# A change to a kernel

A Trainium2 kernel in raw Bass. Each change is traced through the code before it is run; then its result is given, and at the end why.

## The inputs

From the reference program:

~~~python
kernel_name = 'mk_cond_seq_d2_seqx_r2_cb07d2'
~~~

The reference program's inputs, by name, type and shape:

~~~text
x: float32 [32, 128, 512]
cond_2048: float32 [32, 1024]
mask_BxS_ik0: int32 [32, 128]
mask_BxSx1_fk1: float32 [32, 128, 1]
L0_cond_norm_scale: float32 [512]
L0_cond_norm_bias: float32 [512]
L0_cond_Wq: float32 [512, 512]
L0_cond_bq: float32 [512]
L0_cond_Wk: float32 [512, 512]
L0_cond_bk: float32 [512]
L0_cond_Wv: float32 [512, 512]
L0_cond_bv: float32 [512]
L0_cond_film_emb_W: float32 [1024, 1024]
L0_cond_film_emb_b: float32 [1024]
L0_cond_film_norm_scale: float32 [512]
L0_cond_film_norm_bias: float32 [512]
L0_cond_film_out_W: float32 [512, 512]
L0_cond_film_out_b: float32 [512]
L1_cond_ln_w: float32 [512]
L1_cond_ln_b: float32 [512]
L1_cond_Wq: float32 [512, 512]
L1_cond_bq: float32 [512]
L1_cond_Wk: float32 [512, 512]
L1_cond_bk: float32 [512]
L1_cond_Wv: float32 [512, 512]
L1_cond_bv: float32 [512]
L1_cond_W_emb: float32 [1024, 1024]
L1_cond_b_emb: float32 [1024]
L1_cond_ln2_w: float32 [512]
L1_cond_ln2_b: float32 [512]
L1_cond_W_out: float32 [512, 512]
L1_cond_b_out: float32 [512]
~~~

## The kernel

This version passes the check below. Parts that the changes do not touch are left out, as marked.

~~~python
from contextlib import ExitStack
import concourse.bass as bass
from concourse import mybir
F32 = mybir.dt.float32
F32R = mybir.dt.float32r
I32 = mybir.dt.int32
ALU = mybir.AluOpType
ACT = mybir.ActivationFunctionType
AX = mybir.AxisListType
P = 128
VECTORS = ["norm_scale", "norm_bias", "bk", "film_scale", "film_bias", "film_b"]
MATS = ["k", "v", "q", "o"]
EPS = 1e-5
BIG = 2.0 ** 127
HUGE = 3.0e38
def build_blocks(nc, x, cond, mask0, mask1, weights, film_w, vec_rows, bias_rows, out):
    B, T, D = x.shape
    E = cond.shape[1]
    C = D // P
    EC = E // P
    NT = 2 * B
    PAIR = 2 * T
    Q = P // 32
    HEAD = [D // 16, D // 8]
    NSTEP = NT
    VROWS = vec_rows.shape[0] // 2
    assert T == P and C == 4 and E == 2 * D
# ... lines 28 to 33 left out
    with ctx:
        def sb(name, shape, dt=F32):
            return ctx.enter_context(nc.sbuf_tensor(name, shape, dt))
        def sem(name):
            return ctx.enter_context(nc.semaphore(name))
        X = sb("X", [P, B, D])
        WH = [sb(f"WH_{m}", [P, C, D], F32R) for m in MATS]
        WL = [sb(f"WL_{m}", [P, C, D], F32R) for m in MATS]
        STAGE = sb("STAGE", [P, C, D])
# ... lines 43 to 49 stand in the diff
        KT = sb("KT", [P, Q, 2, 4, 32])
        EK = sb("EK", [P, Q, 2, 2, 2, 32])
        SQ = [sb(f"SQ{n}", [P, D]) for n in range(2)]
        VV = sb("VV", [P, 3, D])
        EQ = sb("EQ", [P, D])
        ATT = sb("ATT", [P, 2, 2 * (P + Q)])
        YN = sb("YN", [P, D])
# ... lines 57 to 61 left out
        MB = [sb(f"MB{n}", [P, PAIR]) for n in range(2)]
        ident = sb("ident", [P, P])
        VALID = [sb(f"VALID{l}", [P, B]) for l in range(2)]
        CT = sb("CT", [P, EC, B])
        G = sb("G", [P, C, B])
        U = sb("U", [P, C, B])
        FA = [sb(f"FA{l}", [P, C, B]) for l in range(2)]
        FC = [sb(f"FC{l}", [P, C, B]) for l in range(2)]
        VC = sb("VC", [P, 2 * VROWS])
        CP = sb("CP", [P, D])
        FOLD = sb("FOLD", [P, B])
        half = sb("half", [P, 1])
        RING = 8
        BNX, BNY = sb("BNX", [P, 6]), sb("BNY", [P, 6])
        MVX = sb("MVX", [P, RING, 2])
# ... lines 77 to 90 left out
        XD = nc.dram_tensor("x_turned", [2, P, Q, 2 * C * 32], F32, kind="Internal").ap()
        KD = nc.dram_tensor("k_turned", [2, P, Q, 2 * C * 32], F32, kind="Internal").ap()
# ... lines 93 to 95 left out
        CTH = [Z[0:B, :], EQ[0:B, :]]
        MI = SQ[1][0:B, 0:T].bitcast(I32)
        MF = SQ[1][0:B, T:2 * T]
        MT = SQ[1][0:B, 2 * T:3 * T]
        STAGES = [STAGE, X[:, 8:12, :], X[:, 12:16, :]] + [STAGE] * 5
        FQ = 2 * D // 4
        FILM0 = X[:, 16:32, :].rearrange("p (k h) n -> p k (h n)", h=2)
        FILM1 = STAGE[:, :, :].rearrange("p c (h n) -> p (c h) n", h=2)
# ... lines 104 to 110 stand in the diff
        low_w = [[sem(f"low_w{n}_{c}") for c in range(C)] for n in range(8)]
        ld_film = [sem(f"ld_film{n}") for n in range(6)]
        ld_vec, ld_mask, ld_cond = sem("ld_vec"), sem("ld_mask"), sem("ld_cond")
        ld_bias = [sem(f"ld_bias{n}") for n in range(6)]
# ... lines 115 to 121 left out
        pe_tq, pe_ty, pe_a = sem("pe_tq"), sem("pe_ty"), sem("pe_a")
        pe_att, pe_y, pe_film = sem("pe_att"), sem("pe_y"), sem("pe_film")
# ... lines 124 to 126 left out
        act_v, act_hh, act_xf, act_xh = sem("act_v"), sem("act_hh"), sem("act_xf"), sem("act_xh")
# ... lines 128 to 133 left out
        dve_xn, dve_xl, dve_x = sem("dve_xn"), sem("dve_xl"), sem("dve_x")
# ... lines 135 to 139 left out
        def vec(l, name, c0=0, n=C):
            r = l * VROWS + row_of[name] + c0
            return VC[:, r:r + n]
        def x_load_of(tile):
            return next(n for n, (a, k) in enumerate(XLOADS) if a <= tile < a + k)
        FILM_STEPS = [(0, 0, D), (0, D, D)] + [(1, n * FQ, FQ) for n in range(4)]
        FILM_SLOTS = [1, 2, 6, 9, 12, 15]
        FIRST = 2
        def placed(g):
            return 16 * Q * (g // 2 + 1)
        def placed_x(g):
            return 16 * Q * ((g - FIRST) // 2 + 1)
        def wait_x_low(eng, m):
            if m > 0:
                eng.wait_ge(dve_xl, min(m, 2 * FIRST))
            if m > 2 * FIRST:
                eng.wait_ge(pool_xl, m - 2 * FIRST)
        def stats_at(s):
# ... lines 158 to 168 stand in the diff
        DRAIN = [("add_x", t0 - 1), ("queries", t2), ("norm_y", t0), ("turn", t1), ("attention", t1), ("heads", t1),
                 ("turn_y", t0), ("turn", t2), ("film", t0), ("mix", t1), ("y", t1), ("attention", t2), ("heads", t2),
                 ("h", t0), ("norm_y", t1), ("mix", t2), ("turn_y", t1), ("film", t1), ("h_low", t0), ("output", t0),
                 ("y", t2), ("h", t1), ("norm_y", t2), ("turn_y", t2), ("film", t2), ("h_low", t1), ("output", t1),
                 ("add_x", t0), ("h", t2), ("add_x", t1), ("h_low", t2), ("output", t2), ("add_x", t2)]
        def bank_out(o):
            return {t1: B_K, t2: B_Q}.get(o, B_VO)
# ... lines 176 to 180 left out
        def low_on_pool(w):
            return [c for c in range(C) if c not in LOW_ON_DVE[w]]
        def split_low(eng, w, chunks):
            for c in chunks:
                wait_weights(eng, w, c)
                eng.wait_ge(act_w, C * w + c + 1)
                eng.tensor_tensor(WL[w % 4][:, c, :], STAGES[w][:, c, :], WH[w % 4][:, c, :].bitcast(F32),
                                  ALU.subtract).then_inc(low_w[w][c], 1)
        def load_mask(eng, g):
            l, r = divmod(g, B // 2)
            src = (mask0, mask1)[l].rearrange("(g t) n -> g (t n)", t=2)[r:r + 1]
            dst = MB[g % 2][:, :].bitcast(I32) if l == 0 else MB[g % 2][:, :]
            eng.dma_start(dst, src.partition_broadcast(P)).then_inc(ld_mb[g % 2], 16)
        block = ctx.enter_context(nc.Block())
        @block.sync
        def _(eng):
            def load_x(n):
                a, k = XLOADS[n]
                eng.dma_start(X[:, a:a + k, :], x[a:a + k].rearrange("b t d -> t b d")).then_inc(ld_x[n], 16)
            def load_w(w):
                src = weights[w // 4][w % 4].rearrange("(c p) n -> p c n", p=P)
                if w < 4:
                    eng.dma_start(STAGES[w][:, :, :], src).then_inc(ld_w[w], 16)
                else:
                    for c in range(C):
                        if w > 4:
                            eng.wait_ge(low_w[w - 1][c], 1)
                        eng.dma_start(STAGE[:, c, :], src[:, c, :]).then_inc(ld_wc[w - 4][c], 16)
            def load_film(n):
                l, a, k = FILM_STEPS[n]
                dst = FILM0[:, :, a:a + k] if l == 0 else FILM1
                eng.dma_start(dst, film_w[l].rearrange("(k p) n -> p k n", p=P)[:, :, a:a + k]).then_inc(ld_film[n], 16)
            def wait_split(w):
                for c in range(C):
                    eng.wait_ge(low_w[w][c], 1)
# ... lines 216 to 218 left out
            def place_x(g):
                n = g - FIRST
                eng.wait_ge(dve_xs, n + 1)
                eng.dma_start(XD[g % 2], XS[:, :, :, :, :].rearrange("p q t c n -> p q (t c n)")).then_inc(st_xd[g % 2], 16)
                eng.wait_ge(st_xd[g % 2], 16 * (n // 2 + 1))
                eng.wait_ge(act_xf, 2 * g)
                src = XD[g % 2].rearrange("(q f) a r -> a f q r", q=Q)
                for fq in range(Q):
                    eng.dma_start(XT[32 * fq:32 * fq + 32, :, :, :, :].rearrange("p q t c n -> p q (t c n)"), src[fq])\
                       .then_inc(ld_xt[g % 2], 16)
            def place_keys(g):
                eng.wait_ge(dve_kt, 2 * g + 2)
                eng.dma_start(KD[g % 2], KT[:, :, :, :, :].rearrange("p q h a n -> p q (h a n)")).then_inc(st_kd[g % 2], 16)
                eng.wait_ge(st_kd[g % 2], 16 * (g // 2 + 1))
                if g > 0:
                    eng.wait_ge(pe_att, 2 * g)
                src = KD[g % 2].rearrange("(f t) a r -> a t f r", f=Q)
                for tq in range(Q):
                    eng.dma_start(EK[32 * tq:32 * tq + 32, :, :, :, :, :].rearrange("p f h t c n -> p f (h t c n)"), src[tq])\
                       .then_inc(ld_ek[g % 2], 16)
            def store(b):
                eng.wait_ge(dve_x, B + b + 1)
                eng.dma_start(out[b], X[:, b, :]).then_inc(st_out, 16)
            load_x(0)
            load_x(1)
            load_w(0)
            load_w(1)
            load_w(2)
            load_x(2)
            for r in range(3):
                eng.dma_start(BB[:, r, :], bias_rows[r:r + 1].partition_broadcast(P)).then_inc(ld_bias[r], 16)
            load_film(0)
            load_x(3)
            load_film(1)
            wait_split(0)
            load_w(3)
            wait_split(1)
            load_x(4)
            wait_split(2)
            load_x(5)
            for s in range(1, NT):
                if s >= B + 4:
                    store(s - B - 4)
# ... lines 262 to 281 stand in the diff
                if s == B:
                    load_second_bias(2, pool_bo)
                    load_w(6)
# ... lines 285 to 294 stand in the diff
        @block.gpsimd
        def _(eng):
            eng.memset(ident[:, :], 0.0).then_inc(pool_own, 1)
            eng.wait_ge(pool_own, 1)
            eng.affine_select(out=ident[:, :], in_=ident[:, :], compare_op=ALU.not_equal, fill=1.0,
# ... lines 300 to 310 left out
            def root_x(n):
                eng.wait_ge(dve_stat, n + 1)
                r = n % RING
                if n - RING >= 2 * FIRST:
                    eng.wait_ge(act_xn, n - RING - 2 * FIRST + 1)
                if n < 2 * FIRST:
                    root(MVX[:, r, 1:2], VEX[:, :], RSX[:, r:r + 1]).then_inc(pool_x, 1)
                else:
                    root(MVX[:, r, 1:2], VEX[:, :], RSX[:, r:r + 1]).then_inc(pool_own, 1)
                    own[0] += 1
                    eng.wait_ge(pool_own, own[0])
                    eng.tensor_scalar(NBX[:, r:r + 1], MVX[:, r, 0:1], RSX[:, r:r + 1], -1.0, ALU.mult, ALU.mult)\
# ... lines 323 to 332 left out
            def add_bo(i):
                l, b = divmod(i, B)
                if i < 2 * FIRST:
                    eng.wait_ge(dve_xn, 2 * (i // 2) + 2)
                else:
                    eng.wait_ge(act_xn, i - 2 * FIRST + 1)
                if b == 0:
                    eng.wait_ge(ld_bias[3 * l + 2], 16)
                eng.tensor_tensor(X[:, b, :], X[:, b, :], BB[:, 2, :], ALU.add).then_inc(pool_bo, 1)
            def queries(i):
                w = HEAD[i // B]
                eng.wait_ge(dve_qm, i + 1)
                sq = SQ[i % 2][:, :].rearrange("p (h n) -> p h n", n=w)
                eng.tensor_tensor(sq, sq, QM[:, 0:D // w].unsqueeze(2).to_broadcast([P, D // w, w]), ALU.subtract)\
                   .then_inc(pool_q, 1)
            def x_low(m):
                g, p = divmod(m, 2)
# ... lines 350 to 356 stand in the diff
                mb = MB[g % 2][:, :]
                if g < B // 2:
                    ins = eng.tensor_scalar(mb, mb.bitcast(I32), 1.0, -BIG, ALU.is_equal, ALU.mult)
                else:
                    ins = eng.tensor_scalar(mb, mb, 1.0, 1.0e6, ALU.subtract, ALU.mult)
                ins.then_inc(pool_mb, 1)
            root_x(0)
            root_x(1)
            mask_of_keys(0)
            split_low(eng, 2, low_on_pool(2))
            root_x(2)
            root_x(3)
# ... lines 369 to 374 stand in the diff
                    root_x(n)
# ... lines 376 to 382 stand in the diff
                for w in SPLIT_END.get(s, []):
                    split_low(eng, w, low_on_pool(w))
            queries(NT - 1)
            root_y(NT - 2)
            root_y(NT - 1)
        @block.scalar
        def _(eng):
# ... lines 390 to 395 left out
            def split_high(w, chunks=range(C)):
                if w in LAST_USE:
                    eng.wait_ge(LAST_USE[w], B)
                for c in chunks:
                    wait_weights(eng, w, c)
                    eng.activation(WH[w % 4][:, c, :], STAGES[w][:, c, :], ACT.Copy).then_inc(act_w, 1)
            def exp_k(i):
                eng.wait_ge(dve_ka, i + 1)
                p = i % 2
                for t in range(2):
                    for cc in range(2):
                        a = 2 * t + cc
                        e = eng.activation(SK[:, p, a, :], SK[:, p, a, :], ACT.Exp, bias=KN[:, t, cc:cc + 1],
                                           accum_out=SE[:, a:a + 1])
                e.then_inc(act_ek, 1)
            def norm_y(o):
                eng.wait_ge(pool_y, o + 1)
                eng.activation(YN[:, :], YN[:, :], ACT.Identity, bias=NBY[:, :], scale=RSY[:, :]).then_inc(act_yn, 1)
            def exp_q(j):
                eng.wait_ge(pe_tq, j + 1)
                eng.wait_ge(pe_y, j)
                eng.activation(EQ[:, :], PS[:, B_TQ, :], ACT.Exp).then_inc(act_eq, 1)
            def film(o):
                l, b = divmod(o, B)
# ... lines 420 to 422 left out
                for c in range(C):
                    z = eng.activation(Z[:, c * P:c * P + P], PS[:, B_TY, c * P:c * P + P], ACT.Identity,
# ... lines 425 to 429 left out
            def values(i):
                l, b = divmod(i, B)
                eng.wait_ge(dve_v, i + 1)
                eng.wait_ge(dve_mask, 1)
                v = VV[:, i % 3, :]
                eng.activation(v, v, ACT.Copy, scale=VALID[l][:, b:b + 1]).then_inc(act_v, 1)
            def heads(j):
                eng.wait_ge(pe_att, j + 1)
                eng.wait_ge(pe_y, j)
                eng.activation(ATT[:, :, Q:Q + 2 * P], PS[:, B_ATT, :].rearrange("p (b n) -> p b n", b=2), ACT.Copy)\
                   .then_inc(act_att, 1)
            def conditioning_sums(n):
                k = FILM_STEPS[n][2]
                eng.wait_ge(pe_film, n + 1)
                eng.wait_ge(pe_fold, n)
                eng.activation(CP[:, 0:k], PS[:, B_Q, 0:k], ACT.Copy).then_inc(act_cp, 1)
            def h_high(o):
                eng.wait_ge(dve_h, o + 1)
                eng.wait_ge(pe_o, o)
                eng.activation(HH[:, :], H[:, :], ACT.Copy).then_inc(act_hh, 1)
            def x_turned(m):
                g, p = divmod(m, 2)
                l = g // (B // 2)
                if g < FIRST:
                    eng.wait_ge(pe_a, m + 1)
                elif p == 0:
# ... lines 456 to 476 stand in the diff
                if g == FIRST:
                    eng.wait_ge(pe_a, 2 * FIRST)
                else:
                    eng.wait_ge(dve_xs, g - FIRST)
                r = n % RING
# ... lines 482 to 490 stand in the diff
                eng.activation(CTH[n], COND[:, n * D:n * D + D], ACT.Tanh, scale=0.5).then_inc(act_cond, 1)
            split_high(2)
            for s in SLOTS:
# ... lines 494 to 519 stand in the diff
                    exp_q(n)
                elif stage == "heads":
                    heads(n)
                elif stage == "norm_y":
# ... lines 524 to 529 left out
        def _(eng):
            def bank(b, a=0, n=512):
                return PS[:, b, a:a + n]
            def split_product(dst, left, right, fresh=None):
# ... lines 534 to 539 stand in the diff
                return mm
# ... lines 541 to 548 stand in the diff
                    f = (2 * p + cc) * P
                    ws = [lambda c: WH[0][:, c, f:f + P], lambda c: WL[0][:, c, f:f + P]]
                    dst = bank(B_K, cc * PAIR, PAIR)
                    mm = split_product(dst, ws, xs, fresh=(4 * l if i % B == 0 and cc == 0 else None))
                mm.then_inc(pe_k, 1)
            def project_x(i, mat, dst, done):
                l, g, t = i // B, i // 2, i % 2
                xs = [lambda c: XH[g % 2][:, c, t * T:t * T + T], lambda c: XL[g % 2][:, c, t * T:t * T + T]]
                ws = [lambda c: WH[mat][:, c, :], lambda c: WL[mat][:, c, :]]
                split_product(dst, xs, ws, fresh=(4 * l + mat if i % B == 0 else None)).then_inc(done, 1)
            def values(i):
                eng.wait_ge(dve_v, i)
                if i >= 4:
                    eng.wait_ge(dve_x, i - 3)
                project_x(i, 1, bank(B_VO), pe_v)
            def queries(i):
                eng.wait_ge(dve_q, i)
                eng.wait_ge(act_cp, sum(s <= i for s in FILM_SLOTS))
                project_x(i, 2, bank(B_Q), pe_q)
            def turn_queries(j):
                eng.wait_ge(pool_q, j + 1)
                eng.wait_ge(act_eq, j)
                for c in range(C):
                    mm = eng.transpose(bank(B_TQ, c * P, P), SQ[j % 2][:, c * P:c * P + P], ident[:, :])
                mm.then_inc(pe_tq, 1)
            def turn_y(o):
                eng.wait_ge(act_yn, o + 1)
                eng.wait_ge(act_z, o)
                eng.wait_ge(dve_film, sum(s < o + 3 for s in FILM_SLOTS))
                for c in range(C):
                    mm = eng.transpose(bank(B_TY, c * P, P), YN[:, c * P:c * P + P], ident[:, :])
                mm.then_inc(pe_ty, 1)
            def attention(j):
# ... lines 582 to 588 left out
                for c in range(C):
                    for f in range(0, P, 32):
# ... lines 591 to 593 left out
                        mm = eng.matmul(PS[f:f + 32, B_ATT, c * P + a:c * P + a + w],
                                        vs if l == 0 else ks, ks if l == 0 else vs,
                                        start=True, stop=True, tile_position=(0, f))
                mm.then_inc(pe_att, 1)
            def mix(j):
# ... lines 599 to 604 stand in the diff
                for c in range(C):
                    mm = eng.matmul(bank(B_Y + c // 2, (c % 2) * W, W), EQ[:, c * P:c * P + P],
                                    ATT[:, c // 2, (c % 2) * W:(c % 2 + 1) * W], start=True, stop=True)
                mm.then_inc(pe_y, 1)
            def output(o):
# ... lines 610 to 612 left out
                eng.wait_ge(dve_v, min(o + 4, NT))
                if o == NT - 3:
                    eng.wait_ge(dve_x, o)
                hs = [lambda c: HH[:, c * P:c * P + P], lambda c: HL[:, c * P:c * P + P]]
# ... lines 617 to 627 stand in the diff
                eng.wait_ge(ld_film[n], 16)
                eng.wait_ge(dve_cond, 2)
                eng.wait_ge(dve_q, FILM_SLOTS[n])
                w = FILM0[:, :, a:a + k] if l == 0 else FILM1
                for c in range(EC):
                    g = c % 4
                    mm = eng.matmul(PS[g * B:(g + 1) * B, B_Q, 0:k], CT[:, c, :], w[:, c, :],
                                    start=(c < 4), stop=(c >= EC - 4), tile_position=(0, g * B))
                mm.then_inc(pe_film, 1)
            def conditioning_fold(n):
                eng.wait_ge(act_cp, n + 1)
                eng.wait_ge(act_z, max(FILM_SLOTS[n] - 2, 0))
                for c in range(FILM_STEPS[n][2] // P):
                    mm = eng.matmul(bank(B_TY, c * B, B), CP[:, c * P:c * P + P], FOLD[:, :], start=True, stop=True)
                mm.then_inc(pe_fold, 1)
            eng.wait_ge(pool_const, 4)
            eng.wait_ge(ld_vec, 16)
            n = 2 * VROWS
            eng.transpose(bank(B_TY, 0, n), VR, ident[0:n, 0:n]).then_inc(pe_vec, 1)
            turn_x(0)
# ... lines 648 to 667 stand in the diff
                        mm = eng.transpose(bank(B_TY, (EC + l) * B, B), MT if l == 0 else MF, ident[0:B, 0:B])
# ... lines 669 to 689 stand in the diff
                elif stage == "attention":
                    attention(n)
                elif stage == "mix":
                    mix(n)
# ... lines 694 to 698 left out
        def _(eng):
            own = [0]
            def then(ins):
                own[0] += 1
                ins.then_inc(dve_own, 1)
                eng.wait_ge(dve_own, own[0])
            def stat_x(n):
                if n < B:
                    if n in [a for a, _ in XLOADS]:
# ... lines 708 to 710 left out
                then(eng.bn_stats(BNX[:, :], X[:, n % B, :]))
                if n >= RING:
                    eng.wait_ge(pool_x, n - RING + 1)
                eng.bn_aggr(MVX[:, n % RING, :], BNX[:, :]).then_inc(dve_stat, 1)
                eng.wait_ge(dve_stat, n + 1)
# ... lines 716 to 726 stand in the diff
                eng.wait_ge(act_xn, 2 * (g - FIRST) + 2)
                if g > FIRST:
                    eng.wait_ge(st_xd[(g - 1) % 2], 16 * ((g - 1 - FIRST) // 2 + 1))
                for t in range(2):
                    ins = eng.transpose(XS[:, :, t, :, :].rearrange("p q c n -> p c q n"),
                                        XN[:, t, :].rearrange("p (c q n) -> p c q n", c=C, q=Q))
                ins.then_inc(dve_xs, 1)
            def x_low(m):
                g, p = divmod(m, 2)
                eng.wait_ge(act_xh, m + 1)
# ... lines 737 to 743 stand in the diff
                eng.wait_ge(pe_k, i + 1)
                eng.wait_ge(pool_mb, g + 1)
                if i >= 2:
                    eng.wait_ge(dve_kt, i - 1)
                sk = SK[:, p, :, :]
                mb = MB[g % 2][:, :].rearrange("p (t n) -> p t n", t=2).unsqueeze(1).to_broadcast([P, 2, 2, T])
                then(eng.tensor_tensor(sk.rearrange("p (t c) n -> p c t n", t=2),
                                       PS[:, B_K, :].rearrange("p (c t n) -> p c t n", c=2, t=2), mb, ALU.add))
                then(eng.tensor_reduce(KM[:, :, :].rearrange("p t c -> p (t c)"), sk, AX.X, ALU.max))
                bk = vec(l, "bk", 2 * p, 2).unsqueeze(1).to_broadcast([P, 2, 2])
                then(eng.tensor_tensor(KB[:, :, :], KM[:, :, :], bk, ALU.add))
                eng.tensor_tensor(KN[:, :, :], bk, KB[:, :, :], ALU.subtract).then_inc(dve_ka, 1)
            def normalise_keys(i):
                eng.wait_ge(act_ek, i + 1)
                sk = SK[:, i % 2, :, :]
                then(eng.reciprocal(RE[:, :], SE[:, :]))
                eng.tensor_tensor(sk, sk, RE[:, :].unsqueeze(2).to_broadcast([P, 4, T]), ALU.mult).then_inc(dve_kn, 1)
            def turn_keys(i):
                g, p = divmod(i, 2)
                sk = SK[:, p, :, :]
                eng.wait_ge(dve_kn, i + 1)
                if p == 0 and g > 0:
                    eng.wait_ge(st_kd[(g - 1) % 2], 16 * ((g - 1) // 2 + 1))
                eng.transpose(KT[:, :, p, :, :].rearrange("p q a n -> p a q n"),
                              sk.rearrange("p a (q n) -> p a q n", q=Q)).then_inc(dve_kt, 1)
            def queries(i):
                w = HEAD[i // B]
                eng.wait_ge(pe_q, i + 1)
                if i % B == 0:
                    eng.wait_ge(ld_bias[3 * (i // B) + 1], 16)
                if i >= 2:
                    eng.wait_ge(pe_tq, i - 1)
                eng.tensor_tensor(SQ[i % 2][:, :], PS[:, B_Q, :], BB[:, 1, :], ALU.add).then_inc(dve_q, 1)
                eng.wait_ge(dve_q, i + 1)
                sq = SQ[i % 2][:, :].rearrange("p (h n) -> p h n", n=w)
                eng.wait_ge(pool_q, i)
                eng.tensor_reduce(QM[:, 0:D // w], sq, AX.X, ALU.max).then_inc(dve_qm, 1)
            def values(i):
                eng.wait_ge(pe_v, i + 1)
                if i % B == 0:
                    eng.wait_ge(ld_bias[3 * (i // B)], 16)
                if i >= 3:
                    eng.wait_ge(pe_att, i - 2)
                eng.tensor_tensor(VV[:, i % 3, :], PS[:, B_VO, :], BB[:, 0, :], ALU.add).then_inc(dve_v, 1)
            def second_ones():
                w = HEAD[1]
                eng.wait_ge(pe_y, B)
                for h in range(P // w):
                    ATT_h = ATT[h * w:(h + 1) * w, :, :]
                    eng.memset(ATT_h[:, :, 2 * h:2 * h + 2], 1.0)
                    ins = eng.memset(ATT_h[:, :, 2 * P + Q + 2 * h:2 * P + Q + 2 * h + 2], 1.0)
                ins.then_inc(dve_ones, 1)
            def zero_attention():
                eng.wait_ge(act_xf, 2 * FIRST)
                eng.memset(PS[:, B_ATT, :], 0.0).then_inc(dve_zero, 1)
            def mixed(j):
                eng.wait_ge(pe_y, j + 1)
                ps = PS[:, B_Y:B_Y + 2, 0:Q]
                sums = bass.AP(tensor=ps.tensor, offset=ps.offset, ap=[ps.ap[0], ps.ap[1], [Q + 2 * P, 2], [1, Q]])
                then(eng.reciprocal(RQ[:, :].rearrange("p (b s q) -> p b s q", b=2, s=2), sums))
                eng.wait_ge(pe_ty, j)
                eng.tensor_tensor(YN[:, :].rearrange("p (b h n) -> p b h n", b=2, n=32),
                                  PS[:, B_Y:B_Y + 2, Q:Q + 2 * P].rearrange("p b (h n) -> p b h n", n=32),
# ... lines 807 to 821 left out
            def add_x(o):
# ... lines 823 to 825 left out
                eng.tensor_tensor(X[:, b, :], PS[:, bank_out(o), :], X[:, b, :], ALU.add).then_inc(dve_x, 1)
            def conditioning(n):
# ... lines 828 to 830 left out
                ps = PS[:, B_TY, 0:cn * B].rearrange("p (c b) -> p c b", c=cn)
                here = slice(c0, c0 + cn)
# ... lines 833 to 839 left out
                else:
                    then(eng.tensor_tensor(U[:, here, :], ps, wide(vec(l, "film_b", C + c0, cn)), ALU.add))
# ... lines 842 to 845 left out
            def start():
                eng.wait_ge(pool_const, 4)
                for g in range(Q):
                    a, z = 32 * g, 32 * g + 32
                    eng.memset(ATT[a:z, :, g:g + 1], 1.0)
                    eng.memset(ATT[a:z, :, 2 * P + Q + g:2 * P + Q + g + 1], 1.0)
                eng.tensor_reduce(FOLD[:, :], ident[:, :].rearrange("p (g b) -> p b g", b=B), AX.X, ALU.add)
# ... lines 853 to 855 left out
            def start_valid():
                eng.wait_ge(pe_valid, 1)
                eng.tensor_copy(VALID[1][:, :], PS[:, B_TY, (EC + 1) * B:(EC + 2) * B])
                eng.tensor_copy(VALID[0][:, :], PS[:, B_TY, EC * B:(EC + 1) * B]).then_inc(dve_valid, 1)
            def start_cond():
                eng.wait_ge(act_cond, 2)
                for n in range(2):
                    half_c = COND[:, n * D:n * D + D]
                    ins = eng.scalar_tensor_tensor(out=half_c, in0=CTH[n], scalar=1.0, in1=half_c,
                                                   op0=ALU.add, op1=ALU.mult)
                ins.then_inc(dve_cond, 1)
            def start_count():
                eng.wait_ge(pe_count, 1)
                u = U[:, 0, :]
                then(eng.tensor_scalar(u, PS[:, B_TQ, 0:B], 0.0, HUGE, ALU.is_equal, ALU.mult))
# ... lines 871 to 874 left out
                eng.tensor_scalar(CT[:, :, :], PS[:, B_TY, 0:EC * B].rearrange("p (k b) -> p k b", k=EC), 0.5, None,
                                  ALU.mult).then_inc(dve_cond, 1)
            start()
            stat_x(0)
            stat_x(1)
            eng.wait_ge(pe_vec, 1)
            eng.tensor_copy(VC[:, :], PS[:, B_TY, 0:2 * VROWS]).then_inc(dve_vec, 1)
# ... lines 882 to 937 stand in the diff
                    queries(n)
                elif stage == "y":
                    mixed(n)
                elif stage == "h":
# ... lines 942 to 946 left out
def kernel(**inputs):
    import numpy as np
    import concourse.bacc as bacc
# ... lines 950 to 963 left out
        "vec_rows": np.concatenate([g[v] for g in got for v in VECTORS]).reshape(-1, P),
        "bias_rows": np.stack([g[v] for g in got for v in ("bv", "bq", "bo")]),
    }
    for l, g in enumerate(got):
# ... lines 968 to 974 stand in the diff
    out = nc.dram_tensor("out_x", a["x"].shape, F32, kind="ExternalOutput").ap()
    build_blocks(nc, ap["x"], ap["cond"], ap["mask0"], ap["mask1"],
                 [[ap[f"w{m}{l}"] for m in MATS] for l in range(2)], [ap["film0"], ap["film1"]],
                 ap["vec_rows"], ap["bias_rows"], out)
    r = run_bass_kernel_spmd(nc, [arrays], core_ids=[0])
    return r.results[0]["out_x"]
~~~

## The check

Each version is built for the chip and then run in the instruction-level simulator with its race detector on. The run must end, and the outputs must be finite and agree with the reference within bounds. A version can fail by a data race, a semaphore race, a deadlock, NaN or inf, wrong values, a read of memory that it has not written, or a refusal by the build. The simulator fills memory that was never written with NaN and refuses most reads of bytes that still belong to an earlier tile. The race detector takes semaphore waits and drains, with what follows from them, as order. Queue order serves between TensorE's matmuls and transposes, except in the row-tile case below; on another engine it does not order a compute instruction's write after an earlier compute instruction's read, whatever the distance. It also counts as data races, when nothing orders them, two engines on one PSUM bank and 32-partition quadrant, reads included; two matmuls from different row tiles of one tiling mode into one bank and quadrant; and two Pool instructions in which different Q7 cores both read or both write the same 16 partitions, the cores being counted from each operand's start partition. A wait on an engine's compute instruction covers its earlier compute instructions. Most reads of SBUF or PSUM bytes last written under another tensor's name are refused, padding included.

## Change 1, to the kernel above

~~~diff
--- before.py
+++ after.py
@@ -43,7 +43,7 @@
         XN = sb("XN", [P, 2, D])
         XS = sb("XS", [P, Q, 2, C, 32])
         XT = sb("XT", [P, Q, 2, C, 32])
-        XF = sb("XF", [P, 2, PAIR])
+        XF = [sb(f"XF{n}", [P, 2, PAIR]) for n in range(2)]
         XH = [sb(f"XH{n}", [P, C, PAIR], F32R) for n in range(2)]
         XL = [sb(f"XL{n}", [P, C, PAIR], F32R) for n in range(2)]
         SK = sb("SK", [P, 2, 4, T])
@@ -104,7 +104,8 @@
         PS = ctx.enter_context(nc.psum_tensor("PS", [P, 8, 512], F32))
         B_K, B_VO, B_Q, B_XK, B_TQ, B_TY, B_Y = 0, 1, 2, 3, 4, 5, 6
         B_ATT = B_XK
-        XLOADS = [(0, 1), (1, 1), (2, 2), (4, 4), (8, 4), (12, 4), (16, 8), (24, 8)]
+        B_X = [B_XK, B_Y]
+        XLOADS = [(0, 1), (1, 1), (2, 2), (4, 4), (8, 4), (12, 4)] + [(n, 2) for n in range(16, B, 2)]
         ld_x = [sem(f"ld_x{n}") for n in range(len(XLOADS))]
         ld_w = [sem(f"ld_w{n}") for n in range(4)]
         ld_wc = [[sem(f"ld_w{n}_{c}") for c in range(C)] for n in range(4, 8)]
@@ -158,11 +159,13 @@
             return [4, 5] if s == 0 else [s + 5] if s + 5 < NT else []
         def norm_at(s):
             return stats_at(s)
+        def keys_at(s):
+            return [NT - 1] if s == NT - 2 else []
         def block_turn_at(s):
             g = (s + 3) // 2
             return [g] if s % 2 == 1 and FIRST <= g < NT // 2 else []
-        LOW_ON_DVE = [range(C), range(C), [3], [], range(2), range(2, C), range(C), []]
-        SPLIT_MID, SPLIT_LATE, SPLIT_END = {31: [4], 32: [6]}, {31: [5]}, {1: [3], 34: [7]}
+        LOW_ON_DVE = [range(C), range(C), [1, 2, 3], [], range(2), range(3), range(2), []]
+        SPLIT_FIRST, SPLIT_LAST, SPLIT_END = {B: [5]}, {B - 1: [4], B: [6]}, {1: [3], 34: [7]}
         LAST_USE = {4: pe_k, 5: pe_v, 6: pe_q, 7: pe_o}
         SLOTS = range(NT)
         t0, t1, t2 = NT - 3, NT - 2, NT - 1
@@ -262,20 +265,8 @@
                 if s % 2 == 0 and s + 2 < NT:
                     eng.wait_ge(dve_ka, s)
                     load_mask(eng, s // 2 + 1)
-                for g in block_turn_at(s) if s > 1 else []:
+                for g in block_turn_at(s):
                     place_x(g)
-                if s == 3:
-                    eng.wait_ge(pe_film, 2)
-                    load_x(6)
-                    load_x(7)
-                    wait_split(3)
-                for n in range(2, 6):
-                    if s == FILM_SLOTS[n - 1] + 1:
-                        eng.wait_ge(pe_film, n)
-                        load_film(n)
-                if s == FILM_SLOTS[-1] + 1:
-                    eng.wait_ge(pe_film, 6)
-                    load_w(4)
                 if s == B - 1:
                     load_w(5)
                     load_second_bias(0, dve_v)
@@ -285,10 +276,22 @@
                     load_second_bias(1, dve_q)
                 if s == B + 1:
                     load_w(7)
-                if s % 2 == 1:
+                if s % 2 == 1 and s < NT - 2:
                     place_keys(s // 2)
-                for g in block_turn_at(s) if s == 1 else []:
-                    place_x(g)
+                if s == NT - 2:
+                    place_keys(NT // 2 - 1)
+                if s == 3:
+                    eng.wait_ge(pe_film, 2)
+                    wait_split(3)
+                if 3 <= s < 11:
+                    load_x(s + 3)
+                for n in range(2, 6):
+                    if s == FILM_SLOTS[n - 1] + 1:
+                        eng.wait_ge(pe_film, n)
+                        load_film(n)
+                if s == FILM_SLOTS[-1] + 1:
+                    eng.wait_ge(pe_film, 6)
+                    load_w(4)
             for b in range(B - 4, B):
                 store(b)
             eng.wait_ge(st_out, 16 * B)
@@ -350,7 +353,7 @@
                 eng.wait_ge(act_xh, m + 1)
                 eng.wait_ge(pe_q, 2 * g - 2)
                 dst = slice(2 * p, 2 * p + 2)
-                eng.tensor_tensor(XL[g % 2][:, dst, :], XF[:, :, :], XH[g % 2][:, dst, :].bitcast(F32),
+                eng.tensor_tensor(XL[g % 2][:, dst, :], XF[p][:, :, :], XH[g % 2][:, dst, :].bitcast(F32),
                                   ALU.subtract).then_inc(pool_xl, 1)
             def mask_of_keys(g):
                 eng.wait_ge(ld_mb[g % 2], 16 * (g // 2 + 1))
@@ -369,6 +372,8 @@
             for s in SLOTS:
                 if s >= 1:
                     queries(s - 1)
+                for w in SPLIT_FIRST.get(s, []):
+                    split_low(eng, w, low_on_pool(w))
                 if 2 * FIRST <= s + 2 < NSTEP:
                     x_low(s + 2)
                 for n in stats_at(s):
@@ -376,7 +381,7 @@
                 add_bo(s)
                 if s % 2 == 1 and s + 1 < NT:
                     mask_of_keys((s + 1) // 2)
-                for w in SPLIT_MID.get(s, []) + SPLIT_LATE.get(s, []):
+                for w in SPLIT_LAST.get(s, []):
                     split_low(eng, w, low_on_pool(w))
                 if s - 2 >= 0:
                     root_y(s - 2)
@@ -456,21 +461,20 @@
                     eng.wait_ge(ld_xt[g % 2], placed_x(g))
                 if m == 0:
                     eng.wait_ge(dve_vec, 1)
-                wait_x_low(eng, m)
-                eng.wait_ge(act_xh, m)
+                wait_x_low(eng, m - 1)
                 for cc in range(2):
                     if g < FIRST:
-                        src = PS[:, B_XK, cc * PAIR:(cc + 1) * PAIR].rearrange("p (t q n) -> p t q n", t=2, q=Q)
+                        src = PS[:, B_X[p], cc * PAIR:(cc + 1) * PAIR].rearrange("p (t q n) -> p t q n", t=2, q=Q)
                     else:
                         src = XT[:, :, :, 2 * p + cc, :].rearrange("p q t n -> p t q n")
-                    f = eng.activation(XF[:, cc, :].rearrange("p (t q n) -> p t q n", t=2, q=Q), src, ACT.Identity,
+                    f = eng.activation(XF[p][:, cc, :].rearrange("p (t q n) -> p t q n", t=2, q=Q), src, ACT.Identity,
                                        bias=vec(l, "norm_bias", 2 * p + cc, 1),
                                        scale=vec(l, "norm_scale", 2 * p + cc, 1))
                 f.then_inc(act_xf, 1)
                 eng.wait_ge(act_xf, m + 1)
                 if g >= 2:
                     eng.wait_ge(pe_q, 2 * g - 2)
-                eng.activation(XH[g % 2][:, 2 * p:2 * p + 2, :], XF[:, :, :], ACT.Copy).then_inc(act_xh, 1)
+                eng.activation(XH[g % 2][:, 2 * p:2 * p + 2, :], XF[p][:, :, :], ACT.Copy).then_inc(act_xh, 1)
             def norm_x(n):
                 g, t = divmod(n, 2)
                 eng.wait_ge(pool_x, n + 1)
@@ -482,9 +486,8 @@
                 eng.activation(XN[:, t, :], X[:, n % B, :], ACT.Identity, bias=NBX[:, r:r + 1],
                                scale=RSX[:, r:r + 1]).then_inc(act_xn, 1)
             x_turned(0)
-            split_high(0, range(2))
             x_turned(1)
-            split_high(0, range(2, C))
+            split_high(0)
             split_high(1)
             eng.wait_ge(ld_cond, 16)
             for n in range(2):
@@ -494,26 +497,32 @@
                 i, j, o, m = s, s - 2, s - 3, s + 2
                 if 0 <= o:
                     norm_y(o)
+                for w in SPLIT_FIRST.get(s, []):
+                    split_high(w)
                 if s in FILM_SLOTS:
                     conditioning_sums(FILM_SLOTS.index(s))
+                if s < 2:
+                    exp_k(i)
                 if m < NSTEP:
                     x_turned(m)
                 if 0 <= j:
                     exp_q(j)
                 if 0 <= o:
                     film(o)
-                exp_k(i)
+                if 2 <= s < NT - 1:
+                    exp_k(i)
                 if 0 <= j:
                     heads(j)
-                for w in SPLIT_MID.get(s, []):
-                    split_high(w)
                 if 0 <= o:
                     h_high(o)
                 values(i)
-                if s > 0:
-                    for n in (norm_at(0) if s == 1 else []) + norm_at(s):
-                        norm_x(n)
-                for w in SPLIT_LATE.get(s, []) + SPLIT_END.get(s, []):
+                for w in SPLIT_LAST.get(s, []):
+                    split_high(w)
+                for n in keys_at(s):
+                    exp_k(n)
+                for n in norm_at(s):
+                    norm_x(n)
+                for w in SPLIT_END.get(s, []):
                     split_high(w)
             for stage, n in DRAIN:
                 if stage == "turn":
@@ -534,6 +543,9 @@
                 for c in range(C):
                     if fresh is not None:
                         eng.wait_ge(low_w[fresh][c], 1)
+                    if fresh == 0 and c % 2 == 0:
+                        eng.wait_ge(act_xh, c // 2 + 1)
+                        eng.wait_ge(dve_xl, c // 2 + 1)
                     for a, b in ((0, 0), (0, 1), (1, 0)):
                         mm = eng.matmul(dst, left[a](c), right[b](c), start=(c == 0 and a + b == 0),
                                         stop=(c == C - 1 and a == 1))
@@ -541,8 +553,9 @@
             def keys(i):
                 g, p = divmod(i, 2)
                 l = i // B
-                eng.wait_ge(act_xh, 2 * g + 2)
-                wait_x_low(eng, 2 * g + 2)
+                if i > 0:
+                    eng.wait_ge(act_xh, 2 * g + 2)
+                    wait_x_low(eng, 2 * g + 2)
                 eng.wait_ge(dve_ka, i)
                 xs = [lambda c: XH[g % 2][:, c, :], lambda c: XL[g % 2][:, c, :]]
                 for cc in range(2):
@@ -599,6 +612,8 @@
                 eng.wait_ge(act_eq, j + 1)
                 eng.wait_ge(act_att, j + 1)
                 eng.wait_ge(dve_yr, j)
+                if j == 0:
+                    eng.wait_ge(act_xf, 2 * FIRST)
                 if j >= B:
                     eng.wait_ge(dve_ones, 1)
                 W = P + Q
@@ -617,11 +632,14 @@
                 ws = [lambda c: WH[3][:, c, :], lambda c: WL[3][:, c, :]]
                 split_product(bank(bank_out(o)), hs, ws, fresh=(4 * l + 3 if o % B == 0 else None)).then_inc(pe_o, 1)
             def turn_x(m):
+                g, p = divmod(m, 2)
                 eng.wait_ge(dve_xn, m + 1)
-                eng.wait_ge(act_xf, m)
+                if m >= 2:
+                    eng.wait_ge(act_xf, m - 1)
                 for cc in range(2):
                     for t in range(2):
-                        mm = eng.transpose(bank(B_XK, cc * PAIR + t * T, T), XN[:, t, cc * P:cc * P + P], ident[:, :])
+                        f = (2 * p + cc) * P
+                        mm = eng.transpose(bank(B_X[p], cc * PAIR + t * T, T), XN[:, t, f:f + P], ident[:, :])
                 mm.then_inc(pe_a, 1)
             def conditioning(n):
                 l, a, k = FILM_STEPS[n]
@@ -648,20 +666,19 @@
             turn_x(1)
             for s in SLOTS:
                 i, j, o, m = s, s - 2, s - 3, s + 2
-                if 0 <= i < NT:
+                if s < NT - 1:
                     keys(i)
                 if s in FILM_SLOTS:
                     conditioning(FILM_SLOTS.index(s))
-                if 0 <= j < NT:
+                if 0 <= j:
                     turn_queries(j)
-                if 0 <= o < NT:
+                if 0 <= o:
                     turn_y(o)
-                if 0 <= i < NT:
-                    values(i)
-                if 0 <= j < NT:
+                values(i)
+                for n in keys_at(s):
+                    keys(n)
+                if 0 <= j:
                     attention(j)
-                if 1 <= s and m < 2 * FIRST:
-                    turn_x(m)
                 if s == 0:
                     eng.wait_ge(dve_mask_rows, 1)
                     for l in range(2):
@@ -669,21 +686,23 @@
                     mm.then_inc(pe_valid, 1)
                 if s in FILM_SLOTS:
                     conditioning_fold(FILM_SLOTS.index(s))
-                if 0 <= i < NT:
+                if s != B:
                     queries(i)
                 if s == 0:
-                    turn_x(m)
-                if s == 0:
+                    turn_x(2)
+                    turn_x(3)
                     eng.wait_ge(dve_valid, 1)
                     eng.matmul(bank(B_TQ, 0, B), ones, VALID[0][:, :], start=True, stop=True).then_inc(pe_count, 1)
                     eng.wait_ge(dve_cond, 1)
                     for k in range(EC):
                         mm = eng.transpose(bank(B_TY, k * B, B), COND[:, k * P:k * P + P], ident[0:B, 0:B])
                     mm.then_inc(pe_cond, 1)
-                if 0 <= j < NT:
+                if 0 <= j:
                     mix(j)
-                if 0 <= o < NT:
+                if 0 <= o:
                     output(o)
+                if s == B:
+                    queries(i)
             for stage, n in DRAIN:
                 if stage == "turn":
                     turn_queries(n)
@@ -716,11 +735,13 @@
             def norm_x(m):
                 g, p = divmod(m, 2)
                 eng.wait_ge(pool_x, 2 * g + 2)
-                eng.wait_ge(pe_a, m)
+                if g > 0:
+                    eng.wait_ge(pe_a, m - 1)
                 for t in range(2):
                     n = 2 * g + t
                     r = n % RING
-                    ins = eng.tensor_scalar(XN[:, t, 0:2 * P], X[:, n % B, 2 * p * P:2 * (p + 1) * P], MVX[:, r, 0:1],
+                    f = slice(2 * p * P, 2 * (p + 1) * P)
+                    ins = eng.tensor_scalar(XN[:, t, f], X[:, n % B, f], MVX[:, r, 0:1],
                                             RSX[:, r:r + 1], ALU.subtract, ALU.mult)
                 ins.then_inc(dve_xn, 1)
             def turn_blocks(g):
@@ -737,7 +758,7 @@
                 if g >= 2:
                     eng.wait_ge(pe_q, 2 * g - 2)
                 dst = slice(2 * p, 2 * p + 2)
-                eng.tensor_tensor(XL[g % 2][:, dst, :], XF[:, :, :], XH[g % 2][:, dst, :].bitcast(F32),
+                eng.tensor_tensor(XL[g % 2][:, dst, :], XF[p][:, :, :], XH[g % 2][:, dst, :].bitcast(F32),
                                   ALU.subtract).then_inc(dve_xl, 1)
             def keys(i):
                 l, g, p = i // B, i // 2, i % 2
@@ -882,56 +903,65 @@
             norm_x(0)
             norm_x(1)
             x_low(0)
-            split_low(eng, 0, range(2))
             x_low(1)
-            split_low(eng, 0, range(2, C))
+            split_low(eng, 0, range(C))
             start_masks()
             split_low(eng, 1, LOW_ON_DVE[1])
             stat_x(2)
             stat_x(3)
-            start_cond()
+            split_low(eng, 2, LOW_ON_DVE[2])
+            norm_x(2)
+            norm_x(3)
             for s in SLOTS:
                 i, j, o, m = s, s - 2, s - 3, s + 2
                 if s >= 4:
                     add_x(s - 4)
                 if s >= 1:
                     queries(s - 1)
-                if 0 < s and m < 2 * FIRST:
-                    norm_x(m)
+                for w in SPLIT_FIRST.get(s, []):
+                    split_low(eng, w, LOW_ON_DVE[w])
                 for g in block_turn_at(s) if s > 1 else []:
                     turn_blocks(g)
-                keys(i)
+                if s < NT - 1:
+                    keys(i)
                 if s == 0:
-                    split_low(eng, 2, LOW_ON_DVE[2])
                     values(i)
-                    norm_x(m)
                     start_valid()
+                    start_cond()
+                    x_low(2)
+                    normalise_keys(i)
                     start_count()
+                    x_low(3)
                 for n in stats_at(s):
                     stat_x(n)
                 if 0 <= o:
                     h_mul(o)
-                for w in SPLIT_MID.get(s, []):
-                    split_low(eng, w, LOW_ON_DVE[w])
                 if s > 0:
                     values(i)
                 if j == B:
                     second_ones()
-                normalise_keys(i)
+                if 0 < s < NT - 1:
+                    normalise_keys(i)
                 if 0 <= o:
                     h_low(o)
-                if m < 2 * FIRST:
-                    x_low(m)
+                for w in SPLIT_LAST.get(s, []):
+                    split_low(eng, w, LOW_ON_DVE[w])
                 if s in FILM_SLOTS:
                     conditioning(FILM_SLOTS.index(s))
-                turn_keys(i)
+                if s < NT - 1:
+                    turn_keys(i)
+                for n in keys_at(s):
+                    keys(n)
                 if 0 <= j:
                     mixed(j)
+                for n in keys_at(s):
+                    normalise_keys(n)
+                    turn_keys(n)
                 if s == 1:
                     zero_attention()
                 for g in block_turn_at(s) if s == 1 else []:
                     turn_blocks(g)
-                for w in SPLIT_LATE.get(s, []) + SPLIT_END.get(s, []):
+                for w in SPLIT_END.get(s, []):
                     split_low(eng, w, LOW_ON_DVE[w])
             for stage, n in DRAIN:
                 if stage == "queries":
@@ -968,7 +998,7 @@
         for m in MATS:
             arrays[f"w{m}{l}"] = g[m]
         arrays[f"film{l}"] = g["film"]
-    nc = bacc.Bacc("TRN2", target_bir_lowering=False, num_devices=1, dynamic_dma_scratch_size=4096)
+    nc = bacc.Bacc("TRN2", target_bir_lowering=False, num_devices=1, dynamic_dma_scratch_size=2048)
     arrays = {f"in_{k}": np.ascontiguousarray(v) for k, v in arrays.items()}
     ap = {k[3:]: nc.dram_tensor(k, v.shape, mybir.dt.from_np(v.dtype), kind="ExternalInput").ap()
           for k, v in arrays.items()}
~~~

### Trace

1. Hunks in order.
 - XF becomes two buffers, XF0 and XF1.
 - B_X = [3, 6]. XLOADS grows to 14 entries, the last eight being two tiles each.
 - keys_at is new. LOW_ON_DVE and the SPLIT tables change.
 - Sync: place_x(2) moves ahead of place_keys(0); loads 6..13 spread over slots 3..10; the film loads of the slots and load_w(4) follow place_keys; place_keys(31) is at slot 62.
 - Pool: x_low reads XF[p]; SPLIT_FIRST and SPLIT_LAST positions are used.
 - ACT: x_turned uses B_X[p] and XF[p], loses the `act_xh` wait and waits `wait_x_low(m - 1)`. split_high(0) is joined. exp_k goes before x_turned for s < 2. norm_x(4), norm_x(5) move to slot 0.
 - PE: per-chunk waits for keys(0); mix(0) waits act_xf 4; turn_x uses the bank and columns of p; turn_x(2), turn_x(3) are in slot 0; queries(32) comes after output(29); keys(63) is in slot 62.
 - DVE: norm_x fills both halves of XN; norm_x(2), norm_x(3) precede the slots; x_low(2), x_low(3) and start_cond are in slot 0; keys(63) is in slot 62.
 - The DMA scratch size goes from 4096 to 2048.

2. XLOADS with B = 32 (FILM0 is X tiles 16..31, and the asserts give D = 512). Indices 6..13 cover tiles 16, 18, ..., 30. `if 3 <= s < 11: load_x(s + 3)` issues 6..13, each once. Slot 3 first waits `pe_film, 2`, so the FILM0 bytes are released. Tile 16 is first wanted by stat_x in slot 11, tile 30 in slot 25. Closed.

3. Does reuse of XF[p] lose its order? For m = 2 the ACT write to XF0 must follow x_low(0) and the ACT copy of XF0 to XH. `wait_x_low(eng, 1)` gives dve_xl >= 1, and x_low(0) itself waited act_xh >= 1, so both readers are covered. For m = 6 the wait is pool_xl >= 1, which is x_low(4), whose own wait is act_xh >= 5. For m = 63 it is pool_xl >= 58, through x_low(61). The removed act_xh wait is replaced transitively.

4. XN and the startup banks. norm_x(0) and norm_x(1) write columns 0:256 and 256:512. norm_x(2) waits pe_a >= 1, norm_x(3) waits pe_a >= 2, which are the transposes that read those columns. turn_x(2) writes bank 3 after act_xf >= 1, turn_x(3) writes bank 6 after act_xf >= 2. mix(0) writes bank 6 only after act_xf >= 4. ACT norm_x(4) waits pe_a >= 4 before it overwrites XN. No overlap remains.

5. keys(0) on PE. At c = 0 it waits act_xh >= 1 and dve_xl >= 1, at c = 2 both >= 2. XH and XL chunks 0,1 come from m = 0 and chunks 2,3 from m = 1, so the counts match. The cc = 1 product has fresh None but follows those waits on the same queue. Closed.

6. DVE before the slots. split_low(2) on chunks 1..3 needs act_w up to 12 from ACT split_high(2), which stands before ACT's slots. norm_x(2) waits pool_x >= 4: root_x(3) on Pool follows split_low(2) on chunk 0, fed by the same split_high(2). Can ACT be stuck before that? It needs only x_turned(0), x_turned(1), the weight splits and the tanh pair, all fed by earlier DVE, PE and load work. DVE reaches slot 0.

7. DVE slot 0, in queue order: keys(0), values(0), start_valid, start_cond, x_low(2), normalise_keys(0), start_count, x_low(3), then stat_x(4), stat_x(5). ACT slot 0: exp_k(0), x_turned(2), values(0), norm_x(4), norm_x(5). Then ACT slot 1: conditioning_sums(0), exp_k(1), x_turned(3).
 - x_low(2) waits `eng.wait_ge(act_xh, m + 1)` = 3. x_turned(2) needs pe_a >= 3, from PE turn_x(2) after queries(0), and dve_xl >= 1. Both are available, so it passes.
 - normalise_keys(0) needs act_ek >= 1 from exp_k(0), which precedes x_turned(2). It passes.
 - start_count needs pe_count, which PE increments after turn_x(3), needing dve_xn 4 and act_xf 2, and after dve_valid. These are met.

8. Who supplies x_low(3)? It waits act_xh >= 4. The act_xh increments are one per x_turned: m = 0 and 1 before the slots, m = 2 in ACT slot 0. The fourth is x_turned(3), issued by `if m < NSTEP: x_turned(m)` with m = s + 2 = 3, so in ACT slot 1. The ACT loop body is printed whole, and the only calls outside it are x_turned(0) and x_turned(1).

9. Can ACT reach x_turned(3)? Before it come norm_x(4) and norm_x(5): `for n in norm_at(s): norm_x(n)` now runs at s = 0 with [4, 5]. norm_x(4) waits `eng.wait_ge(pool_x, n + 1)` = 5. pool_x 5 needs Pool root_x(4), which begins with `eng.wait_ge(dve_stat, n + 1)` = 5. dve_stat 5 is incremented by DVE stat_x(4), in `for n in stats_at(s)` below x_low(3) in the same slot. So DVE x_low(3) waits for ACT x_turned(3), behind ACT norm_x(4), which waits for Pool root_x(4), which waits for DVE stat_x(4), behind x_low(3). The cycle is closed. The preloop calls are only stat_x(0..3), so no other increment breaks it.

10. A second cycle stands independently. In ACT slot 1, `if s < 2: exp_k(i)` precedes x_turned(3), and exp_k(1) waits dve_ka >= 2. That increment is the last line of DVE keys(1), in slot 1, behind x_low(3). Even if norm_x(4) passed, conditioning_sums(0) and exp_k(1) would hold x_turned(3) for ever. In the earlier order x_turned(m) came before exp_k(i), norm_at(0) ran in slot 1, and DVE x_low(3) followed keys(1) and normalise_keys(1), so neither cycle existed there. The Trainium skill describes the ScalarE and VectorE queues as strict FIFO, so no later instruction can pass a blocked one.

11. The middle, briefly. split 4 at the end of slot 31 waits pe_k >= 32 from keys(31) in PE slot 31. load_w(5) then waits low_w[4]. split 5 in slot 32 waits pe_v >= 32, already issued. low_w[6] is made after values(32), and PE queries(32) waits for it only after mix(30) and output(29), which feed the engines concerned. No cycle is seen there.

12. The end. DVE keys(63) follows normalise_keys(62) and turn_keys(62), so KN and SE are free, and SK[:, 1] was released by dve_kt >= 62. ACT exp_k(63) comes after values(62). place_keys(31) waits dve_kt 64 and pe_att 62; attention(61) uses the blocks of place_keys(30), issued at s = 61. That closes.

13. Ranking. The startup wait cycles of steps 9 and 10 are certain on every schedule and are met in slot 0, before any later slot. The waits named are printed, and no data race was found on the way to them. The forecast is a run that stops with DVE on act_xh >= 4, ACT on pool_x >= 5 and Pool on dve_stat >= 5.

Verdict before the run: it deadlocks (chance of passing: 3 in 100).

### Result

The version deadlocked.

~~~text
DeadlockException: Deadlock detected!
simulate(): machine quiescent with 48 timeline(s) still parked — deadlock:
  core 0 I-12313: parked on SemWait { wait: SyncWait { sync_type: semaphore, id: 216, ant_name: Some("act_xh"), wait_mode: sem_ge_imm, wait_value: Some(4), wait_reg: None }, receive_overhead_ns: 7 }
  core 0 I-2363: parked on SemWait { wait: SyncWait { sync_type: semaphore, id: 185, ant_name: Some("pool_x"), wait_mode: sem_ge_imm, wait_value: Some(5), wait_reg: None }, receive_overhead_ns: 4 }
  core 0 I-5042: parked on SemWait { wait: SyncWait { sync_type: semaphore, id: 218, ant_name: Some("dve_q"), wait_mode: sem_ge_imm, wait_value: Some(1), wait_reg: None }, receive_overhead_ns: 29 }
[cut]
~~~

## Trying a fix

Steps 8 to 10 found it. In the message DVE `x_low(3)` is parked on `act_xh` 4 and ACT `norm_x(4)` on `pool_x` 5. The `dve_q` 1 wait is PE's `conditioning(0)`. ACT must issue `x_turned(3)` in slot 0, before these blockers.

~~~diff
--- before.py
+++ after.py
@@ -504,6 +504,8 @@
                 if s < 2:
                     exp_k(i)
-                if m < NSTEP:
+                if s != 1 and m < NSTEP:
                     x_turned(m)
+                if s == 0:
+                    x_turned(3)
                 if 0 <= j:
                     exp_q(j)
~~~

`x_turned(3)` now needs only `pe_a` 4 from PE slot 0 and `dve_xl` 2 from before the slots, so `x_low(3)`, `stat_x(4)`, `norm_x(4)` and `exp_k(1)` follow without a cycle. `XF[1]` is free by `dve_xl` 2, and the call count stays at 64. The remaining risk is a fault that the early stop hid, in left-out lines, around slot 32 or at the end; none is seen in the printed waits. Chance of passing: 82 in 100.

The patched version passed the check.

The run bears out that ACT's order was part of the ring and shows no second fault that the check would report; the patched version was not run on a chip. The patch cures the fault, drops no wait and keeps the change whole. "ACT must issue `x_turned(3)` in slot 0" is too strong: by the printed waits, `x_low(3)` behind `keys(1)` in DVE slot 1 would also break the ring, an order that was not run.

## Why change 1 failed

The deciding rule is in the code's waits, plus the Trainium skill's strict FIFO for the ScalarE and VectorE queues: a call whose increment is needed must not stand behind a wait that the needing engine's later work feeds. By that rule a chip would hang too (not run). Before change 1, `x_low(m)` for m = 3 stood in DVE slot 1 after stat_x(4), and ACT ran norm_x(4) after x_turned(3).

The trace in hindsight. Step 9 decided it. Step 13 is false where it says the cycles "of steps 9 and 10" are "met in slot 0": the ACT wait of step 10, exp_k(1) on `dve_ka` >= 2, stands in ACT slot 1 and was never reached. That second cycle is real in the printed order, not run, and the patched version lacks it, since x_turned(3) now precedes exp_k(1). Pool parked on `dve_stat` >= 5 is likely, but the printed message does not show it. Step 9 also leans on the left-out end of root_x for the `pool_x` increment. The pass of the patched version, which keeps the lines of steps 11 and 12, supports finding no cycle there.

To carry over. When work is moved ahead on one engine, at startup or later, check that each increment it waits for is issued by the other engine before any wait that depends on the first engine's later instructions.
